# Mamba cross-attention block followed by a gated top-2 mixture-of-experts feed-forward

A Trainium2 kernel in raw Bass, and a series of changes to it. Each change is traced through the code, then its result is given.

The kernel runs a software pipeline over `NB` = 4 batches, as bodies -1 to 4, where one body prepares the next batch, scans the current one and does the feed-forward of the previous one. Each body has `GB` = 32 slots, and the tables `JOBS`, `READS` and `STEPS` say in which slot each compute engine issues the work they list. The tensor engine puts its results into three rotating PSUM banks `wk`, counted by `filled` and `drained`; the vector engine scans state pairs through the four-slot `ring`; the scalar engine does activations and the pool weights and sums. SP moves nearly all DRAM data. Semaphores alone order the engines, with thresholds computed from the batch, chunk and group.

## The inputs

The reference program's inputs, by name, type and shape:

~~~text
x: float32 [4, 512, 512]
ctx_1024: float32 [4, 512, 256]
g_xattn: float32 [1]
g_ffn: float32 [1]
L0_xattn_in_proj_w: float32 [512, 256]
L0_xattn_conv_w: float32 [512, 4]
L0_xattn_conv_b: float32 [512]
L0_xattn_x_proj_w: float32 [48, 512]
L0_xattn_dt_proj_w: float32 [512, 16]
L0_xattn_dt_proj_b: float32 [512]
L0_xattn_A_log: float32 [512, 16]
L0_xattn_D: float32 [512]
L0_ffn_gate_w: float32 [8, 512]
L0_ffn_wd: float32 [8, 128, 512]
L0_ffn_bd: float32 [8, 128]
L0_ffn_wu: float32 [8, 512, 128]
L0_ffn_bu: float32 [8, 512]
L0_ffn_ws_d: float32 [128, 512]
L0_ffn_bs_d: float32 [128]
L0_ffn_ws_u: float32 [512, 128]
L0_ffn_bs_u: float32 [512]
~~~

## The kernel

This version passes the check below.

~~~python
from contextlib import ExitStack
import concourse.bass as bass
from concourse import mybir
ALU = mybir.AluOpType
ACT = mybir.ActivationFunctionType
F32 = mybir.dt.float32
BF16 = mybir.dt.bfloat16
U32 = mybir.dt.uint32
P = 128
NB = 4
L = 512
DM = 512
DCTX = 256
KC = DCTX // P
NW = DM // P
NS = 16
PAIR = 2
NG = NS // PAIR
GB = NW * NG
R = 16
TAPS = 4
PADDED = TAPS - 1 + L
NX = 8
NE = NX + 1
NT = L // P
RING = 4
LAG = 2
LOW = 64
EPS = 1e-5
DMA = 16
PARTS = 3
NC = PARTS * NX
POOL_CONSTS = 8 + PARTS + NX
PICK_STEPS = 7
ROUTE_STEPS = 20
JOBS = {
    "y": [1, 9, 17, 25],
    "dt": [3, 11, 19, 27],
    "in_proj": [1, 9, 17, 21],
    "x_proj": [25],
    "mean": [3],
    "var": [5],
    "down": [5, 7, 8, 10, 11, 12, 13, 14, 15],
    "scale": [8],
    "logits": [9],
    "comb": [12],
    "mix": [13, 14, 15, 16, 16, 17, 18, 18],
    "up": [20, 22, 24, 28],
}
READS = {
    "y": [3, 11, 19, 27],
    "dt": [4.5, 12.5, 20.5, 28.5],
    "in_proj": [2.5, 10.5, 18.5, 22.5],
    "x_proj": [26.5],
    "mean": [4.5],
    "var": [6.5],
    "down": [7.5, 8.5, 9.5, 12.5, 13.5, 14.5, 15.5, 16.5, 17.5],
    "scale": [9.5],
    "logits": [10.5],
    "comb": [13.5],
    "mix": [14.5, 15.5, 16.5, 17.5, 17.5, 18.5, 19.5, 19.5],
    "up": [22.5, 24.5, 26.5, 30.5],
}
STEPS = {
    "start_up": [18, 21, 23, 26],
    "skip": [1.5, 9.5, 17.5, 25.5],
    "conv": [3.5, 11.5, 19.5, 22.5],
    "fix": [5.5, 13.5, 21.5, 29.5],
    "shares": [11.5],
    "add": [1, 5, 7, 9, 13, 15, 17, 21, 23, 25, 29, 31],
    "share_exp": [11.5],
    "square": [5.5],
    "silu_z": [4.5, 12.5, 20.5, 28.5],
    "silu_u": [4.5, 12.5, 20.5, 23.5],
    "gelu": [13.5, 16.5, 18.5],
}
PROLOGUE = {
    ("job", "in_proj"): [0, 1, 2, 3], ("job", "x_proj"): [6],
    ("step", "in_proj"): [1.5, 2.5, 3.5, 4.5], ("step", "x_proj"): [7],
    ("step", "conv"): [2.5, 3.5, 4.5, 5.5], ("step", "silu_u"): [3, 4, 5, 6],
}
UP_SPLIT = 4
GELUS = [(0, UP_SPLIT), (UP_SPLIT, 7), (7, NE)]
PAIRS = NG // 2
def windows_before(b, c):
    return is_int(b, 0) and c > 0 or b_ffn(b) and (b_scan(b) or c == 0)
def takes_part(b, name, k):
    if name == "y":
        return windows_before(b, k)
    if name in ("dt", "fix"):
        return (b_scan(b) or k == NW - 1) and not is_int(b, NB) and not (is_int(b, NB - 1) and k == NW - 1)
    if name == "add":
        return windows_before(b, k // (PAIRS - 1)) if k % (PAIRS - 1) == 0 else b_scan(b)
    if name in ("skip", "silu_z"):
        return b_scan(b)
    if name in ("in_proj", "x_proj", "conv", "silu_u"):
        return b_prep(b)
    return b_ffn(b)
def due(b, time, *tables):
    if is_int(b, -1):
        tables = [{name: PROLOGUE.get((kind, name), table[name]) for name in table}
                  for kind, table in (("job" if table is JOBS else "step", table) for table in tables)]
    return [(name, k) for table in tables for name in table for k, t in enumerate(table[name])
            if t == time and takes_part(b, name, k)]
def is_int(b, value):
    return isinstance(b, int) and b == value
def b_prep(b):
    return not (isinstance(b, int) and b >= NB - 1)
def b_ffn(b):
    return not (isinstance(b, int) and b <= 0)
def b_scan(b):
    return not (isinstance(b, int) and (b < 0 or b == NB))
def jobs_of_body(b):
    return [job for slot in range(GB) for job in due(b, slot, JOBS)]
BEFORE_FIRST = len(jobs_of_body(-1))
BEFORE_FULL = BEFORE_FIRST + len(jobs_of_body(0))
PER_FULL = len(jobs_of_body(1))
WORK_BANKS = 3
assert PER_FULL % WORK_BANKS == 0, PER_FULL
ORDER = {b: jobs_of_body(b) for b in range(-1, NB + 1)}
BEFORE = {-1: 0, 0: BEFORE_FIRST, NB: BEFORE_FULL + (NB - 2) * PER_FULL + len(ORDER[NB - 1])}
BEFORE.update({b: BEFORE_FULL + (b - 1) * PER_FULL for b in range(1, NB)})
def work(b, name, k=0):
    if isinstance(b, int):
        j = BEFORE[b] + ORDER[b].index((name, k))
        return j % WORK_BANKS, j // WORK_BANKS + 1
    j = BEFORE_FULL - PER_FULL + ORDER[1].index((name, k))
    return j % WORK_BANKS, b * (PER_FULL // WORK_BANKS) + (j // WORK_BANKS + 1)
def mamba_moe_kernel(nc, x, xT, ctxT, g_xattn, g_ffn, in_wT, conv_w, conv_b, xp_wT, dt_wT, dt_b, A_log, D,
                     gate_wT, wdT, bdT, wuT, bu, ws_dT, bs_d, ws_uT, bs_u, out):
    bc_dram = nc.dram_tensor("bc_scratch", (NB, 2 * NS, L), F32, kind="Internal").ap()
    x2_dram = nc.dram_tensor("x2_scratch", (NB, DM, L), F32, kind="Internal").ap()
    with ExitStack() as ctx:
        def sb(name, shape, dt=F32):
            return ctx.enter_context(nc.sbuf_tensor(name, shape, dt))
        def sem(name):
            return ctx.enter_context(nc.semaphore(name))
        decay = ctx.enter_context(nc.psum_tensor("decay", [P, 2, PAIR, L], F32))
        du = ctx.enter_context(nc.psum_tensor("du", [P, L], F32))
        wk = ctx.enter_context(nc.psum_tensor("wk", [P, WORK_BANKS, L], F32))
        in_w = sb("in_w", [P, KC, DM])
        xp_w = sb("xp_w", [P, NW, R + 2 * NS])
        rows_w = sb("rows_w", [LOW + NC + 1, DM])
        dt_w, b_up = rows_w[0:R, :], rows_w[LOW:LOW + NC + 1, :]
        gate_w = sb("gate_w", [P, NW, NX])
        w_down = sb("w_down", [P, NW, NE, P])
        w_up = sb("w_up", [P, NE, DM])
        conv_taps = sb("conv_taps", [P, NW, TAPS])
        conv_bias = sb("conv_bias", [P, NW])
        dt_bias = sb("dt_bias", [P, NW])
        d_skip = sb("d_skip", [P, NW])
        b_down = sb("b_down", [P, NE])
        a_neg = sb("a_neg", [P, NW, NS])
        gates = sb("gates", [P, 2])
        ident = sb("ident", [P, P])
        sel = sb("sel", [NC, NX], BF16)
        expert_no = sb("expert_no", [P, NX])
        consts = sb("consts", [P, 4])
        eps, minus_half, minus_one, one_of_dm = (consts[:, k:k + 1] for k in range(4))
        mean_w = one_of_dm.broadcast_to([P, P])
        ctx_in = sb("ctx_in", [P, KC, L])
        xpad = sb("xpad", [P, TAPS - 1 + L])
        sp_w = xpad[:, TAPS - 1:]
        u = sb("u", [P, NW + 1, L])
        rows_in = sb("rows_in", [LOW + NC + 1, L])
        x_dbl, combT = rows_in[0:R + 2 * NS, :], rows_in[LOW:LOW + NC + 1, :]
        comb_parts = sb("comb_parts", [NC, L], BF16)
        sp_e = sb("sp_e", [P, L])
        sp_l = sb("sp_l", [P, L])
        delta = sb("delta", [P, 2, L])
        bc = sb("bc", [P, NG, 2, PAIR, L])
        z = sb("z", [P, 2, L])
        z_stat = sb("z_stat", [P, 6])
        z_mv = sb("z_mv", [P, 2])
        z_ln = sb("z_ln", [P, 4])
        ring = sb("ring", [P, RING, PAIR, L])
        pair_sum = sb("pair_sum", [P, 2, PAIR, L])
        x_res = sb("x_res", [P, L])
        x2 = sb("x2", [P, NW, L])
        xc = sb("xc", [P, NW, L])
        rstd = sb("rstd", [P, L])
        h = sb("h", [P, NE, L])
        squares = h[:, NE - NW:NE, :]
        logit = sb("logit", [P, NT, NX])
        rstd_col = sb("rstd_col", [P, NT, 1])
        top = sb("top", [P, NT, NX])
        top_no = sb("top_no", [P, NT, NX], U32)
        top_f = sb("top_f", [P, NT, 2])
        share = sb("share", [P, 4, NT, 1])
        pick = sb("pick", [P, 3, NT, NX])
        part16 = sb("part16", [P, NT, NX], BF16)
        parts = sb("parts", [P, NT, PARTS, NX])
        x_out = sb("x_out", [P, 2, L])
        in_w_loaded = sem("in_w_loaded")
        ssm_loaded = sem("ssm_loaded")
        ffn_loaded = sem("ffn_loaded")
        pool_consts = sem("pool_consts")
        dve_consts = sem("dve_consts")
        act_consts = sem("act_consts")
        ctx_loaded = sem("ctx_loaded")
        z_loaded = [sem(f"z_loaded{k}") for k in range(2)]
        res_loaded = sem("res_loaded")
        u_copied = sem("u_copied")
        xdbl_stored = sem("xdbl_stored")
        b_loaded = [sem(f"b_loaded{k}") for k in range(NG)]
        c_loaded = [sem(f"c_loaded{k}") for k in range(NG)]
        x2_stored = sem("x2_stored")
        x2_loaded = [sem(f"x2_loaded{k}") for k in range(2)]
        out_stored = [sem(f"out_stored{k}") for k in range(2)]
        filled = [sem(f"filled{k}") for k in range(WORK_BANKS)]
        drained = [sem(f"drained{k}") for k in range(WORK_BANKS)]
        u_ready = sem("u_ready")
        softplus = sem("softplus")
        sp_fix = sem("sp_fix")
        sp_sum = sem("sp_sum")
        delta_ready = sem("delta_ready")
        du_ready = sem("du_ready")
        exp_ready = sem("exp_ready")
        outer_ready = sem("outer_ready")
        scanned = sem("scanned")
        weighted = sem("weighted")
        skipped = sem("skipped")
        paired = sem("paired")
        pair_added = sem("pair_added")
        conv_step = sem("conv_step")
        z_stats = sem("z_stats")
        z_scale = sem("z_scale")
        siluz_ready = sem("siluz_ready")
        gated = sem("gated")
        x2_ready = sem("x2_ready")
        squared = sem("squared")
        rstd_ready = sem("rstd_ready")
        route_step = sem("route_step")
        route_exp = sem("route_exp")
        gelu_done = sem("gelu_done")
        passed = sem("passed")
        block = ctx.enter_context(nc.Block())
        N_SSM = 8
        N_FFN = 9 + PARTS
        def wait(eng, s, value):
            if not isinstance(value, int) or value > 0:
                eng.wait_ge(s, value)
        def wait_filled(eng, b, name, k=0):
            bank, n = work(b, name, k)
            eng.wait_ge(filled[bank], n)
            return bank
        def wait_drained(eng, b, name, k=0):
            bank, n = work(b, name, k)
            eng.wait_ge(drained[bank], n)
        def apart(eng):
            eng.sem_inc(passed, 1)
        def padded(b, c):
            if not is_int(b, -1):
                return xpad[:]
            return h[:].rearrange("p k l -> p (k l)")[:, c * PADDED:(c + 1) * PADDED]
        def u_place(c):
            return NW if c == NW - 1 else c
        def u_there(eng, b, c):
            if c == NW - 1:
                eng.wait_ge(u_copied, DMA * (b + 1))
            else:
                eng.wait_ge(u_ready, NW * b + c + 1)
        def each_batch(eng, body):
            body(-1)
            body(0)
            with eng.Fori(1, NB - 1) as b:
                body(b)
            body(NB - 1)
            body(NB)
        @block.sync
        def _(sp):
            def load_z(bb, c):
                wait(sp, gated, NW * bb + c - 1)
                apart(sp)
                sp.dma_start(z[:, c % 2, :], x[bb, c * P:(c + 1) * P, :]).then_inc(z_loaded[c % 2], DMA)
            def load_bc(m, g):
                wait(sp, outer_ready, GB * (m - 1) + GB - NG + g + 1)
                wait(sp, weighted, GB * (m - 1) + GB - NG + g + 1)
                apart(sp)
                for k, s in ((0, b_loaded[g]), (1, c_loaded[g])):
                    rows = bc_dram[m, k * NS + PAIR * g:k * NS + PAIR * g + PAIR, :].rearrange("n l -> (n l)")
                    sp.dma_start(bc[:, g, k].rearrange("p n l -> p (n l)"),
                                 rows.rearrange("(o f) -> o f", o=1).broadcast_to([P, PAIR * L])).then_inc(s, DMA)
            def reload_x2(m, d):
                wait(sp, x2_stored, DMA * (m + 1))
                wait(sp, out_stored[d % 2], DMA * (2 * m + d // 2 + 1))
                apart(sp)
                sp.dma_start(x_out[:, d % 2, :], x2_dram[m, d * P:(d + 1) * P, :]).then_inc(x2_loaded[d % 2], DMA)
            def store_out(b, m, d):
                wait_drained(sp, b, "up", d)
                apart(sp)
                sp.dma_start(out[m, d * P:(d + 1) * P, :], x_out[:, d % 2, :]).then_inc(out_stored[d % 2], DMA)
            for k in range(2):
                sp.sem_inc(out_stored[k], DMA)
            sp.dma_start(ctx_in[:], ctxT[0].rearrange("(k p) l -> p k l", p=P)).then_inc(ctx_loaded, DMA)
            sp.dma_start(in_w[:], in_wT.rearrange("(k p) e -> p k e", p=P)).then_inc(in_w_loaded, DMA)
            sp.dma_start(conv_taps[:], conv_w).then_inc(ssm_loaded, DMA)
            sp.dma_start(conv_bias[:], conv_b).then_inc(ssm_loaded, DMA)
            sp.dma_start(xp_w[:], xp_wT.rearrange("(c p) k -> p c k", p=P)).then_inc(ssm_loaded, DMA)
            sp.dma_start(dt_w, dt_wT).then_inc(ssm_loaded, DMA)
            sp.dma_start(dt_bias[:], dt_b).then_inc(ssm_loaded, DMA)
            sp.dma_start(a_neg[:], A_log).then_inc(ssm_loaded, DMA)
            sp.dma_start(d_skip[:], D).then_inc(ssm_loaded, DMA)
            sp.dma_start(gates[:, 0:1], g_xattn.rearrange("(o f) -> o f", o=1).broadcast_to([P, 1])).then_inc(ssm_loaded, DMA)
            load_z(0, 0)
            sp.dma_start(gates[:, 1:2], g_ffn.rearrange("(o f) -> o f", o=1).broadcast_to([P, 1])).then_inc(ffn_loaded, DMA)
            sp.dma_start(gate_w[:], gate_wT.rearrange("(k p) x -> p k x", p=P)).then_inc(ffn_loaded, DMA)
            sp.dma_start(w_down[:, :, 0:NX, :], wdT.rearrange("(k p) x j -> p k x j", p=P)).then_inc(ffn_loaded, DMA)
            sp.dma_start(w_down[:, :, NX, :], ws_dT.rearrange("(k p) j -> p k j", p=P)).then_inc(ffn_loaded, DMA)
            sp.dma_start(w_up[:, 0:NX, :], wuT).then_inc(ffn_loaded, DMA)
            sp.dma_start(w_up[:, NX, :], ws_uT).then_inc(ffn_loaded, DMA)
            sp.dma_start(b_down[:, 0:NX], bdT).then_inc(ffn_loaded, DMA)
            sp.dma_start(b_down[:, NX:NE], bs_d.rearrange("(p o) -> p o", o=1)).then_inc(ffn_loaded, DMA)
            for k in range(PARTS):
                sp.dma_start(b_up[k * NX:(k + 1) * NX, :], bu).then_inc(ffn_loaded, DMA)
            sp.dma_start(b_up[NC:NC + 1, :], bs_u.rearrange("(o d) -> o d", o=1)).then_inc(ffn_loaded, DMA)
            def copy_u(b):
                wait(sp, gated, NW * b)
                sp.wait_ge(u_ready, NW * (b + 1))
                apart(sp)
                sp.dma_start(u[:, NW, :], u[:, NW - 1, :]).then_inc(u_copied, DMA)
            def body(b):
                m = b - 1
                for c in range(NW):
                    if b_scan(b) and c == 1:
                        copy_u(b)
                    if b_ffn(b) and c == 3:
                        reload_x2(m, 2)
                        store_out(b, m, 1)
                        reload_x2(m, 3)
                    if b_scan(b):
                        if not (is_int(b, NB - 1) and c == NW - 1):
                            load_z(b + (c + 1) // NW, (c + 1) % NW) if c < NW - 1 else load_z(b + 1, 0)
                        wait(sp, x2_ready, NW * b + c)
                        apart(sp)
                        sp.dma_start(x_res[:], xT[b, c * P:(c + 1) * P, :]).then_inc(res_loaded, DMA)
                    if b_ffn(b) and c == 0:
                        wait(sp, x2_ready, NW * (m + 1))
                        apart(sp)
                        sp.dma_start(x2_dram[m].rearrange("(k p) l -> p k l", p=P), x2[:]).then_inc(x2_stored, DMA)
                    if b_ffn(b) and c == 1:
                        reload_x2(m, 0)
                        reload_x2(m, 1)
                    if b_ffn(b) and c == 2:
                        store_out(b, m, 0)
                    if b_prep(b) and c == 3:
                        wait_drained(sp, b, "x_proj")
                        apart(sp)
                        sp.dma_start(bc_dram[b + 1], x_dbl[R:R + 2 * NS, :]).then_inc(xdbl_stored, DMA)
                        sp.wait_ge(xdbl_stored, DMA * (b + 2))
                        for g in range(NG):
                            load_bc(b + 1, g)
                            if b_ffn(b) and g == 3:
                                store_out(b, m, 2)
                            if b_ffn(b) and g == 6:
                                store_out(b, m, 3)
                    elif b_ffn(b) and c == 3:
                        store_out(b, m, 2)
                        store_out(b, m, 3)
            each_batch(sp, body)
            for k in range(2):
                sp.wait_ge(out_stored[k], DMA * (2 * NB + 1))
        @block.gpsimd
        def _(pool):
            made = [0]
            def link(ins):
                made[0] += 1
                ins.then_inc(pool_consts, 1)
                pool.wait_ge(pool_consts, made[0])
            link(nc.gpsimd.memset(ident[:], 0.0))
            link(nc.gpsimd.affine_select(out=ident[:], in_=ident[:], compare_op=ALU.not_equal, fill=1.0, base=0,
                                         pattern=[[-1, P]], channel_multiplier=1))
            link(nc.gpsimd.memset(combT, 1.0))
            link(nc.gpsimd.memset(sel[:], 0.0))
            for k in range(PARTS):
                link(nc.gpsimd.affine_select(out=sel[:], in_=sel[:], compare_op=ALU.not_equal, fill=1.0, base=-k * NX,
                                             pattern=[[-1, NX]], channel_multiplier=1))
            for k, value in enumerate((EPS, -0.5, -1.0, 1.0 / DM)):
                link(nc.gpsimd.memset(consts[:, k:k + 1], value))
            for k in range(NX):
                link(nc.gpsimd.memset(expert_no[:, k:k + 1], float(k)))
            assert made[0] == POOL_CONSTS
            def softplus_sum(w, par):
                pool.wait_ge(softplus, 3 * w + 3)
                pool.wait_ge(sp_fix, 2 * w + 2)
                nc.gpsimd.tensor_tensor(sp_l[:], sp_l[:], sp_w, ALU.add).then_inc(sp_sum, 1)
                pool.wait_ge(sp_sum, w + 1)
                nc.gpsimd.tensor_tensor(delta[:, par, :], delta[:, par, :], sp_l[:], ALU.add).then_inc(delta_ready, 1)
            def z_affine(w):
                pool.wait_ge(z_stats, 2 * w + 2)
                wait(pool, siluz_ready, w)
                nc.gpsimd.tensor_tensor(z_ln[:, 0:1], z_mv[:, 1:2], eps, ALU.add)
                nc.gpsimd.tensor_tensor(z_ln[:, 1:2], z_mv[:, 0:1], minus_one, ALU.mult).then_inc(z_scale, 1)
                pool.wait_ge(z_scale, 3 * w + 1)
                nc.gpsimd.tensor_tensor(z_ln[:, 2:3], z_ln[:, 0:1], minus_half, ALU.pow).then_inc(z_scale, 1)
                pool.wait_ge(z_scale, 3 * w + 2)
                nc.gpsimd.tensor_tensor(z_ln[:, 3:4], z_ln[:, 1:2], z_ln[:, 2:3], ALU.mult).then_inc(z_scale, 1)
            def add_to_first(b, k):
                pair = PAIRS * (NW * b + k // (PAIRS - 1)) + k % (PAIRS - 1)
                pool.wait_ge(paired, pair + (k % (PAIRS - 1) > 0))
                nc.gpsimd.tensor_tensor(pair_sum[:, 0], pair_sum[:, 0], pair_sum[:, 1], ALU.add).then_inc(pair_added, 1)
            def residual(w, c):
                pool.wait_ge(gated, w + 1)
                pool.wait_ge(res_loaded, DMA * (w + 1))
                nc.gpsimd.tensor_tensor(x2[:, c, :], x2[:, c, :], x_res[:], ALU.add).then_inc(x2_ready, 1)
            def body(b):
                for slot in range(GB):
                    c, g = slot // NG, slot % NG
                    w = NW * b + c
                    for name, k in due(b, slot, STEPS, READS):
                        if name == "add":
                            add_to_first(b, k)
                        if name == "y":
                            residual(NW * b + k - 1, (k - 1) % NW)
                    if b_scan(b):
                        i = GB * b + slot
                        if g == 1:
                            z_affine(w)
                        pool.wait_ge(scanned, i + 1)
                        if c == 0:
                            pool.wait_ge(c_loaded[g], DMA * (b + 1))
                        nc.gpsimd.tensor_tensor(ring[:, slot % RING], ring[:, slot % RING], bc[:, g, 1],
                                                ALU.mult).then_inc(weighted, 1)
                    for name, k in due(b, slot + 0.5, STEPS, READS):
                        if name == "fix":
                            softplus_sum(NW * b + k + 1, (k + 1) % 2)
            each_batch(pool, body)
        @block.scalar
        def _(act):
            act.wait_ge(ssm_loaded, DMA * N_SSM)
            nc.scalar.activation(a_neg[:], a_neg[:], ACT.Exp).then_inc(act_consts, 1)
            nc.scalar.activation(gates[:, 0:1], gates[:, 0:1], ACT.Tanh).then_inc(act_consts, 1)
            act.wait_ge(pool_consts, POOL_CONSTS)
            act.wait_ge(dve_consts, 2)
            def exps(b, c, g):
                w, i = NW * b + c, GB * b + NG * c + g
                if g == 0:
                    act.wait_ge(delta_ready, w + 1)
                wait(act, scanned, i - 1)
                for n in range(PAIR):
                    last = nc.scalar.activation(decay[:, g % 2, n, 1:L], delta[:, c % 2, 1:L], ACT.Exp,
                                                scale=a_neg[:, c, PAIR * g + n:PAIR * g + n + 1])
                last.then_inc(exp_ready, 1)
            def load_ctx(m):
                act.wait_ge(u_ready, NW * m)
                apart(act)
                nc.scalar.dma_start(ctx_in[:], ctxT[m].rearrange("(k p) l -> p k l", p=P)).then_inc(ctx_loaded, DMA)
            def in_proj_out(b, c):
                bank = wait_filled(act, b, "in_proj", c)
                if not is_int(b, -1):
                    act.wait_ge(conv_step, (TAPS - 1) * (NW * (b + 1) + c))
                    act.wait_ge(sp_sum, NW * b + c + 1)
                nc.scalar.activation(padded(b, c)[:, TAPS - 1:], wk[:, bank, :], ACT.Copy)
                if not is_int(b, -1):
                    if c == NW - 1:
                        act.wait_ge(u_copied, DMA * (b + 1))
                    else:
                        act.wait_ge(skipped, NW * b + c + 1)
                nc.scalar.activation(u[:, c, :], wk[:, bank, :], ACT.Identity, scale=conv_taps[:, c, TAPS - 1:TAPS],
                                     bias=conv_bias[:, c:c + 1]).then_inc(drained[bank], 1)
            def silu_u(b, c):
                act.wait_ge(conv_step, (TAPS - 1) * (NW * (b + 1) + c + 1))
                nc.scalar.activation(u[:, c, :], u[:, c, :], ACT.Silu).then_inc(u_ready, 1)
            def silu_z(b, c):
                w = NW * b + c
                act.wait_ge(z_scale, 3 * w + 3)
                nc.scalar.activation(z[:, c % 2, :], z[:, c % 2, :], ACT.Silu, scale=z_ln[:, 2:3],
                                     bias=z_ln[:, 3:4]).then_inc(siluz_ready, 1)
            def dt_softplus(b, c):
                w, cn = NW * b + c + 1, (c + 1) % NW
                bank = wait_filled(act, b, "dt", c)
                wait(act, sp_fix, 2 * w)
                wait(act, softplus, 3 * w)
                nc.scalar.activation(sp_e[:], wk[:, bank, :], ACT.Abs, bias=dt_bias[:, cn:cn + 1]).then_inc(softplus, 1)
                wait(act, du_ready, w - 1)
                wait(act, exp_ready, NG * (w - 1))
                nc.scalar.activation(delta[:, cn % 2, :], wk[:, bank, :], ACT.Relu, bias=dt_bias[:, cn:cn + 1]).then_inc(drained[bank], 1)
                act.wait_ge(softplus, 3 * w + 1)
                nc.scalar.activation(sp_e[:], sp_e[:], ACT.Exp, scale=-1.0).then_inc(softplus, 1)
                act.wait_ge(softplus, 3 * w + 2)
                wait(act, delta_ready, w)
                nc.scalar.activation(sp_l[:], sp_e[:], ACT.Ln, bias=1.0).then_inc(softplus, 1)
            def what_is_due(b, time):
                m = b - 1
                for name, k in due(b, time, READS, STEPS):
                    if name == "in_proj":
                        in_proj_out(b, k)
                    if name == "x_proj":
                        bank = wait_filled(act, b, name)
                        wait(act, xdbl_stored, DMA * (b + 1))
                        nc.scalar.activation(x_dbl, wk[0:R + 2 * NS, bank, :], ACT.Copy).then_inc(drained[bank], 1)
                    if name == "dt":
                        dt_softplus(b, k)
                    if name == "var":
                        bank = wait_filled(act, b, name)
                        nc.scalar.activation(rstd[:], wk[:, bank, :], ACT.Ln, bias=eps).then_inc(drained[bank], 1)
                        wait_drained(act, b, name)
                        nc.scalar.activation(rstd[:], rstd[:], ACT.Exp, scale=-0.5).then_inc(rstd_ready, 1)
                    if name == "comb":
                        bank = wait_filled(act, b, name)
                        nc.scalar.activation(combT[0:NC, :], wk[0:NC, bank, :], ACT.Copy)
                        nc.scalar.activation(comb_parts[:], wk[0:NC, bank, :], ACT.Copy).then_inc(drained[bank], 1)
                    if name == "share_exp":
                        act.wait_ge(route_step, ROUTE_STEPS * m + 5)
                        nc.scalar.activation(share[:, 1], share[:, 0], ACT.Exp).then_inc(route_exp, 1)
                    if name == "square":
                        wait_drained(act, b, "mean")
                        wait(act, out_stored[(NW - 1) % 2], DMA * (2 * m + 1))
                        nc.scalar.activation(squares, xc[:], ACT.Square).then_inc(squared, 1)
                    if name == "silu_z":
                        silu_z(b, k)
                    if name == "silu_u":
                        silu_u(b, k)
                        if is_int(b, -1) and k == NW - 1:
                            load_ctx(1)
                    if name == "gelu":
                        first, end = GELUS[k]
                        for j in range(max(first, end - 3), end):
                            wait_drained(act, b, "down", j)
                        for j in range(first, end):
                            last = nc.scalar.activation(h[:, j, :], h[:, j, :], ACT.Gelu, bias=b_down[:, j:j + 1])
                        last.then_inc(gelu_done, 1)
            def body(b):
                if b_prep(b) and not is_int(b, -1) and not is_int(b, 0):
                    load_ctx(b + 1)
                for slot in range(GB):
                    what_is_due(b, slot)
                    if b_scan(b):
                        if slot < GB - 1:
                            exps(b, (slot + 1) // NG, (slot + 1) % NG)
                        elif not is_int(b, NB - 1):
                            exps(b + 1, 0, 0)
                    what_is_due(b, slot + 0.5)
                if is_int(b, -1):
                    exps(0, 0, 0)
                if is_int(b, 0):
                    act.wait_ge(ffn_loaded, DMA * N_FFN)
                    nc.scalar.activation(gates[:, 1:2], gates[:, 1:2], ACT.Tanh).then_inc(act_consts, 1)
            each_batch(act, body)
        @block.vector
        def _(dve):
            nc.vector.memset(xpad[:, 0:TAPS - 1], 0.0)
            for c in range(NW):
                nc.vector.memset(padded(-1, c)[:, 0:TAPS - 1], 0.0)
            nc.vector.memset(decay[:, :, :, 0:1], 0.0).then_inc(dve_consts, 1)
            dve.wait_ge(act_consts, 1)
            nc.vector.tensor_scalar(a_neg[:], a_neg[:], -1.0, None, ALU.mult).then_inc(dve_consts, 1)
            def delta_u(b, c):
                w = NW * b + c
                dve.wait_ge(delta_ready, w + 1)
                u_there(dve, b, c)
                wait(dve, outer_ready, NG * w)
                nc.vector.tensor_tensor(du[:], delta[:, c % 2, :], u[:, u_place(c), :], ALU.mult).then_inc(du_ready, 1)
                dve.wait_ge(du_ready, w + 1)
            def group(b, c, g):
                i = GB * b + NG * c + g
                slot = (NG * c + g) % RING
                if c == 0:
                    dve.wait_ge(b_loaded[g], DMA * (b + 1))
                wait(dve, paired, (GB // 2) * b + (NG * c + g - RING) // 2 + 1)
                nc.vector.tensor_tensor(ring[:, slot], du[:, None, :].broadcast_to([P, PAIR, L]), bc[:, g, 0],
                                        ALU.mult).then_inc(outer_ready, 1)
                dve.wait_ge(outer_ready, i + 1)
                dve.wait_ge(exp_ready, i + 1)
                states = ring[:, slot].rearrange("p n l -> p (n l)")
                nc.vector.tensor_tensor_scan(states, decay[:, g % 2].rearrange("p n l -> p (n l)"), states, 0.0,
                                             ALU.mult, ALU.add).then_inc(scanned, 1)
            def skip(b, c):
                w, slot = NW * b + c, NG * c % RING
                dve.wait_ge(weighted, NG * w + 1)
                nc.vector.scalar_tensor_tensor(ring[:, slot, 0, :], u[:, u_place(c), :], d_skip[:, c:c + 1],
                                               ring[:, slot, 0, :], ALU.mult, ALU.add).then_inc(skipped, 1)
            def add_pair(b, k):
                slot, c, r = k % RING, k // NG, k // 2 % PAIRS
                if r == 0:
                    if windows_before(b, c):
                        wait_filled(dve, b, "y", c)
                elif r > 1:
                    dve.wait_ge(pair_added, (PAIRS - 1) * (NW * b + c) + r - 1)
                dve.wait_ge(weighted, GB * b + k + 2)
                if k % NG == 0:
                    dve.wait_ge(skipped, NW * b + k // NG + 1)
                nc.vector.tensor_tensor(pair_sum[:, min(r, 1)], ring[:, slot], ring[:, slot + 1], ALU.add).then_inc(paired, 1)
            def conv(b, c):
                wait_drained(dve, b, "in_proj", c)
                for k in range(TAPS - 1):
                    nc.vector.scalar_tensor_tensor(u[:, c, :], padded(b, c)[:, k:k + L], conv_taps[:, c, k:k + 1], u[:, c, :],
                                                   ALU.mult, ALU.add).then_inc(conv_step, 1)
                    if k < TAPS - 2:
                        dve.wait_ge(conv_step, (TAPS - 1) * (NW * (b + 1) + c) + k + 1)
            def stats_z(b, c):
                w = NW * b + c
                dve.wait_ge(z_loaded[c % 2], DMA * (2 * b + c // 2 + 1))
                wait(dve, z_scale, 3 * w)
                nc.vector.bn_stats(z_stat[:], z[:, c % 2, :]).then_inc(z_stats, 1)
                dve.wait_ge(z_stats, 2 * w + 1)
                apart(dve)
                nc.vector.bn_aggr(z_mv[:], z_stat[:]).then_inc(z_stats, 1)
            def gate(b, k):
                w, c = NW * b + k - 1, (k - 1) % NW
                bank = wait_filled(dve, b, "y", k)
                dve.wait_ge(siluz_ready, w + 1)
                if not is_int(b, 0) and k > 0:
                    dve.wait_ge(x2_stored, DMA * b)
                nc.vector.scalar_tensor_tensor(x2[:, c, :], wk[:, bank, :], gates[:, 0:1], z[:, c % 2, :], ALU.mult,
                                               ALU.mult).then_inc(drained[bank], 1)
                wait_drained(dve, b, "y", k)
                dve.sem_inc(gated, 1)
            def softplus_fix(b, c):
                w = NW * b + c + 1
                dve.wait_ge(softplus, 3 * w + 2)
                if b_prep(b):
                    dve.wait_ge(conv_step, (TAPS - 1) * (NW * (b + 1) + c + 1))
                nc.vector.tensor_scalar(sp_w, sp_e[:], 1.0, -1.0, ALU.add, ALU.add).then_inc(sp_fix, 1)
                dve.wait_ge(sp_fix, 2 * w + 1)
                nc.vector.scalar_tensor_tensor(sp_w, sp_w, -1.0, sp_e[:], ALU.mult, ALU.add).then_inc(sp_fix, 1)
            def centre(b):
                bank = wait_filled(dve, b, "mean")
                nc.vector.tensor_tensor(xc[:], x2[:], wk[:, bank, None, :].broadcast_to([P, NW, L]),
                                        ALU.subtract).then_inc(drained[bank], 1)
                wait_drained(dve, b, "mean")
            def down_out(b, k):
                bank = wait_filled(dve, b, "down", k)
                if k == 0:
                    dve.wait_ge(rstd_ready, b)
                nc.vector.tensor_tensor(h[:, k, :], wk[:, bank, :], rstd[:], ALU.mult).then_inc(drained[bank], 1)
            def over_experts(t):
                return t.broadcast_to([P, NT, NX])
            def linker(b, done):
                steps = [done]
                def link(ins):
                    steps[0] += 1
                    ins.then_inc(route_step, 1)
                    dve.wait_ge(route_step, ROUTE_STEPS * (b - 1) + steps[0])
                return link, steps
            def scale_out(b):
                bank = wait_filled(dve, b, "scale")
                nc.vector.tensor_copy(rstd_col[:].rearrange("p t o -> p (t o)"), wk[:, bank, 0:NT]).then_inc(drained[bank], 1)
            def pick_experts(b):
                link, steps = linker(b, 0)
                bank = wait_filled(dve, b, "logits")
                nc.vector.tensor_copy(logit[:].rearrange("p t x -> p (t x)"), wk[:, bank, 0:NT * NX]).then_inc(drained[bank], 1)
                wait_drained(dve, b, "logits")
                wait_drained(dve, b, "scale")
                link(nc.vector.tensor_tensor(logit[:], logit[:], rstd_col[:].broadcast_to([P, NT, NX]), ALU.mult))
                apart(dve)
                for t in range(NT):
                    last = nc.vector.max(top[:, t, :], logit[:, t, :])
                link(last)
                apart(dve)
                for t in range(NT):
                    last = nc.vector.max_index(top_no[:, t, :], top[:, t, :], logit[:, t, :])
                link(last)
                link(nc.vector.tensor_copy(top_f[:], top_no[:, :, 0:2]))
                link(nc.vector.tensor_tensor(share[:, 0], top[:, :, 1:2], top[:, :, 0:1], ALU.subtract))
                numbers = expert_no[:, None, :].broadcast_to([P, NT, NX])
                link(nc.vector.tensor_tensor(pick[:, 0], numbers, over_experts(top_f[:, :, 0:1]), ALU.is_equal))
                link(nc.vector.tensor_tensor(pick[:, 1], numbers, over_experts(top_f[:, :, 1:2]), ALU.is_equal))
                assert steps[0] == PICK_STEPS
            def shares(b):
                link, steps = linker(b, PICK_STEPS)
                dve.wait_ge(route_exp, b)
                link(nc.vector.tensor_scalar(share[:, 2], share[:, 1], 1.0, None, ALU.add))
                link(nc.vector.reciprocal(share[:, 2], share[:, 2]))
                link(nc.vector.tensor_tensor(share[:, 3], share[:, 1], share[:, 2], ALU.mult))
                link(nc.vector.tensor_tensor(pick[:, 0], pick[:, 0], over_experts(share[:, 2]), ALU.mult))
                link(nc.vector.tensor_tensor(pick[:, 1], pick[:, 1], over_experts(share[:, 3]), ALU.mult))
                link(nc.vector.tensor_tensor(pick[:, 2], pick[:, 0], pick[:, 1], ALU.add))
                link(nc.vector.tensor_copy(part16[:], pick[:, 2]))
                link(nc.vector.tensor_copy(parts[:, :, 0, :], part16[:]))
                link(nc.vector.tensor_tensor(pick[:, 2], pick[:, 2], parts[:, :, 0, :], ALU.subtract))
                link(nc.vector.tensor_copy(part16[:], pick[:, 2]))
                link(nc.vector.tensor_copy(parts[:, :, 1, :], part16[:]))
                link(nc.vector.tensor_tensor(parts[:, :, 2, :], pick[:, 2], parts[:, :, 1, :], ALU.subtract))
                link(nc.vector.tensor_copy(top_f[:, :, 0:1], share[:, 0]))
                assert steps[0] == ROUTE_STEPS
            def mix(b, k):
                m = b - 1
                bank = wait_filled(dve, b, "mix", k)
                dve.wait_ge(gelu_done, len(GELUS) * m + [k < end for _, end in GELUS].index(True) + 1)
                nc.vector.tensor_tensor(h[:, k, :], h[:, k, :], wk[:, bank, :], ALU.mult).then_inc(drained[bank], 1)
            def up_out(b, d):
                m = b - 1
                bank = wait_filled(dve, b, "up", d)
                dve.wait_ge(x2_loaded[d % 2], DMA * (2 * m + d // 2 + 1))
                nc.vector.scalar_tensor_tensor(x_out[:, d % 2, :], wk[:, bank, :], gates[:, 1:2], x_out[:, d % 2, :],
                                               ALU.mult, ALU.add).then_inc(drained[bank], 1)
            def what_is_due(b, time):
                for name, k in due(b, time, READS, STEPS):
                    if name == "y":
                        gate(b, k)
                    if name == "skip":
                        skip(b, k)
                    if name == "conv":
                        conv(b, k)
                    if name == "fix":
                        softplus_fix(b, k)
                    if name == "mean":
                        centre(b)
                    if name == "down":
                        down_out(b, k)
                    if name == "scale":
                        scale_out(b)
                    if name == "logits":
                        pick_experts(b)
                    if name == "shares":
                        shares(b)
                    if name == "mix":
                        mix(b, k)
                    if name == "up":
                        up_out(b, k)
            def body(b):
                for slot in range(GB):
                    c, g = slot // NG, slot % NG
                    what_is_due(b, slot)
                    if b_scan(b):
                        if g == 0:
                            delta_u(b, c)
                        group(b, c, g)
                        if g == 0:
                            stats_z(b, c)
                    if slot % 2 == 0:
                        k = slot - LAG
                        if k >= 0 and b_scan(b):
                            add_pair(b, k)
                        elif k < 0 and b_ffn(b):
                            add_pair(b - 1, GB + k)
                    what_is_due(b, slot + 0.5)
                if is_int(b, 0):
                    dve.wait_ge(act_consts, 3)
            dve.wait_ge(act_consts, 2)
            each_batch(dve, body)
        @block.tensor
        def _(pe):
            pe.wait_ge(in_w_loaded, DMA)
            def job(b, name, k):
                m = b - 1
                bank, n = work(b, name, k)
                wait(pe, drained[bank], n - 1)
                o = wk[:, bank, :]
                if name == "y":
                    pe.wait_ge(pair_added, (PAIRS - 1) * (NW * b + k))
                    for j in range(PAIR):
                        last = nc.tensor.matmul(o, ident[:], pair_sum[:, 0, j, :], start=j == 0, stop=j == PAIR - 1)
                if name == "in_proj":
                    if k == 0:
                        pe.wait_ge(ctx_loaded, DMA * (b + 2))
                    for j in range(KC):
                        last = nc.tensor.matmul(o, in_w[:, j, k * P:(k + 1) * P], ctx_in[:, j, :], start=j == 0, stop=j == KC - 1)
                if name == "x_proj":
                    if is_int(b, -1):
                        pe.wait_ge(ssm_loaded, DMA * N_SSM)
                        pe.wait_ge(pool_consts, POOL_CONSTS)
                    for j in range(NW):
                        pe.wait_ge(u_ready, NW * (b + 1) + j + 1)
                        last = nc.tensor.matmul(o[0:R + 2 * NS, :], xp_w[:, j, :], u[:, j, :], start=j == 0, stop=j == NW - 1)
                if name == "dt":
                    if k == NW - 1:
                        wait_drained(pe, b, "x_proj")
                    kn = (k + 1) % NW
                    last = nc.tensor.matmul(o, dt_w[:, kn * P:(kn + 1) * P], x_dbl[0:R, :], start=True, stop=True)
                if name == "mean":
                    pe.wait_ge(x2_ready, NW * b)
                    for j in range(NW):
                        last = nc.tensor.matmul(o, mean_w, x2[:, j, :], start=j == 0, stop=j == NW - 1)
                if name == "var":
                    pe.wait_ge(squared, m + 1)
                    for j in range(NW):
                        last = nc.tensor.matmul(o, mean_w, squares[:, j, :], start=j == 0, stop=j == NW - 1)
                if name == "scale":
                    pe.wait_ge(rstd_ready, m + 1)
                    for t in range(NT):
                        last = nc.tensor.matmul(o[:, t:t + 1], rstd[:, t * P:(t + 1) * P], ident[:, 0:1], start=True, stop=True)
                if name == "logits":
                    for t in range(NT):
                        for j in range(NW):
                            last = nc.tensor.matmul(o[:, t * NX:(t + 1) * NX], xc[:, j, t * P:(t + 1) * P], gate_w[:, j, :],
                                                    start=j == 0, stop=j == NW - 1)
                if name == "comb":
                    pe.wait_ge(route_step, ROUTE_STEPS * b)
                    for t in range(NT):
                        last = nc.tensor.transpose(o[0:NC, t * P:(t + 1) * P],
                                                   parts[:, t].rearrange("p i x -> p (i x)"), ident[:])
                if name == "down":
                    if k == 0:
                        wait_drained(pe, b, "mean")
                    for j in range(NW):
                        last = nc.tensor.matmul(o, w_down[:, j, k, :], xc[:, j, :], start=j == 0, stop=j == NW - 1)
                if name == "mix":
                    if k == 0:
                        wait_drained(pe, b, "comb")
                    last = nc.tensor.matmul(o, sel[:, k:k + 1].broadcast_to([NC, P]), comb_parts[:], start=True, stop=True)
                if name == "up":
                    if k == 0:
                        wait_mixed(b, bank, UP_SPLIT, NX)
                        pe.wait_ge(gelu_done, len(GELUS) * b)
                    for j in range(UP_SPLIT, NE):
                        last = nc.tensor.matmul(o, w_up[:, j, k * P:(k + 1) * P], h[:, j, :], start=False, stop=j == NE - 1)
                last.then_inc(filled[bank], 1)
            def wait_mixed(b, bank, first, end):
                last = [k for k in range(first, end) if work(b, "mix", k)[0] != bank]
                if last:
                    wait_drained(pe, b, "mix", last[-1])
            def start_up(b, k):
                bank, n = work(b, "up", k)
                wait(pe, drained[bank], n - 1)
                if k == 0:
                    wait_mixed(b, bank, 0, UP_SPLIT)
                nc.tensor.matmul(wk[:, bank, :], b_up[:, k * P:(k + 1) * P], combT, start=True, stop=False)
                for j in range(UP_SPLIT):
                    nc.tensor.matmul(wk[:, bank, :], w_up[:, j, k * P:(k + 1) * P], h[:, j, :], start=False, stop=False)
            def body(b):
                for slot in range(GB):
                    for name, k in due(b, slot, JOBS, STEPS):
                        if name == "start_up":
                            start_up(b, k)
                        elif name in JOBS:
                            job(b, name, k)
                if is_int(b, 0):
                    pe.wait_ge(ffn_loaded, DMA * N_FFN)
            each_batch(pe, body)
_INS = ['x', 'xT', 'ctxT', 'g_xattn', 'g_ffn', 'in_wT', 'conv_w', 'conv_b', 'xp_wT', 'dt_wT', 'dt_b', 'A_log', 'D',
        'gate_wT', 'wdT', 'bdT', 'wuT', 'bu', 'ws_dT', 'bs_d', 'ws_uT', 'bs_u']
def kernel(x, ctx_1024, g_xattn, g_ffn, L0_xattn_in_proj_w, L0_xattn_conv_w, L0_xattn_conv_b, L0_xattn_x_proj_w,
           L0_xattn_dt_proj_w, L0_xattn_dt_proj_b, L0_xattn_A_log, L0_xattn_D, L0_ffn_gate_w, L0_ffn_wd, L0_ffn_bd,
           L0_ffn_wu, L0_ffn_bu, L0_ffn_ws_d, L0_ffn_bs_d, L0_ffn_ws_u, L0_ffn_bs_u):
    import numpy as np
    import concourse.bacc as bacc
    from concourse.bass_utils import run_bass_kernel_spmd
    def by_partition(t):
        t = np.asarray(t)
        return np.swapaxes(t.reshape((NW, P) + t.shape[1:]), 0, 1)
    laid = {
        'x': x, 'xT': np.transpose(x, (0, 2, 1)), 'ctxT': np.transpose(ctx_1024, (0, 2, 1)),
        'g_xattn': g_xattn, 'g_ffn': g_ffn, 'in_wT': np.transpose(L0_xattn_in_proj_w),
        'conv_w': by_partition(L0_xattn_conv_w), 'conv_b': by_partition(L0_xattn_conv_b), 'xp_wT': np.transpose(L0_xattn_x_proj_w),
        'dt_wT': np.transpose(L0_xattn_dt_proj_w), 'dt_b': by_partition(L0_xattn_dt_proj_b), 'A_log': by_partition(L0_xattn_A_log),
        'D': by_partition(L0_xattn_D), 'gate_wT': np.transpose(L0_ffn_gate_w), 'wdT': np.transpose(L0_ffn_wd, (2, 0, 1)),
        'bdT': np.transpose(L0_ffn_bd), 'wuT': np.transpose(L0_ffn_wu, (2, 0, 1)), 'bu': L0_ffn_bu,
        'ws_dT': np.transpose(L0_ffn_ws_d), 'bs_d': L0_ffn_bs_d, 'ws_uT': np.transpose(L0_ffn_ws_u),
        'bs_u': L0_ffn_bs_u,
    }
    nc = bacc.Bacc("TRN2", target_bir_lowering=False, num_devices=1)
    arrays, args = {}, []
    for name in _INS:
        a = np.ascontiguousarray(laid[name])
        arrays[f"in_{name}"] = a
        args.append(nc.dram_tensor(f"in_{name}", a.shape, mybir.dt.from_np(a.dtype), kind="ExternalInput").ap())
    out = nc.dram_tensor("out_T", (NB, DM, L), F32, kind="ExternalOutput").ap()
    mamba_moe_kernel(nc, *args, out)
    r = run_bass_kernel_spmd(nc, [arrays], core_ids=[0])
    return np.ascontiguousarray(np.transpose(r.results[0]["out_T"], (0, 2, 1)))
~~~

## The check

Each version is built for the chip and then run in the instruction-level simulator with its race detector on. The run must end, and the outputs must be finite and agree with the reference within bounds. A version can fail by a data race (a PSUM bank conflict among them), a semaphore race, a deadlock, NaN or inf, wrong values, a read of memory that it has not written, or a refusal by the build. The simulator fills memory that was never written with NaN and refuses most reads of bytes that still belong to an earlier tile.

## Change 1, to the kernel above

~~~diff
--- before.py
+++ after.py
@@ -732,7 +732,8 @@
             each_batch(dve, body)
         @block.tensor
         def _(pe):
-            pe.wait_ge(in_w_loaded, DMA)
+            pe.wait_ge(ssm_loaded, DMA * N_SSM)
+            pe.wait_ge(pool_consts, POOL_CONSTS)
             def job(b, name, k):
                 m = b - 1
                 bank, n = work(b, name, k)
@@ -748,11 +749,8 @@
                     for j in range(KC):
                         last = nc.tensor.matmul(o, in_w[:, j, k * P:(k + 1) * P], ctx_in[:, j, :], start=j == 0, stop=j == KC - 1)
                 if name == "x_proj":
-                    if is_int(b, -1):
-                        pe.wait_ge(ssm_loaded, DMA * N_SSM)
-                        pe.wait_ge(pool_consts, POOL_CONSTS)
+                    pe.wait_ge(u_ready, NW * (b + 2))
                     for j in range(NW):
-                        pe.wait_ge(u_ready, NW * (b + 1) + j + 1)
                         last = nc.tensor.matmul(o[0:R + 2 * NS, :], xp_w[:, j, :], u[:, j, :], start=j == 0, stop=j == NW - 1)
                 if name == "dt":
                     if k == NW - 1:
~~~

The tensor engine now opens with waits on `ssm_loaded` and `pool_consts` in place of `in_w_loaded`, and `x_proj` waits once for all of a batch's `u_ready` counts rather than chunk by chunk. Two things are to be checked: whether `in_w` has fully landed before the first `in_proj` matmul reads it, and whether `u_ready` reaches `NW * (b + 2)` without depending on that `x_proj`.

`in_w` is written by one SP DMA, issued just ahead of the eight loads that add 16 each to `ssm_loaded`; no wait names `in_w_loaded` any more. The tensor engine waits for `DMA * N_SSM` = 128, which takes every increment of all eight, `conv_taps` among them. `in_w` and `conv_taps` both have 128 partitions outermost. The Trainium skill's page "DMA: Bandwidth & Descriptors" states that such a transfer uses all 16 engines and that an engine's increment lands only after every earlier write from that engine. The 16 increments of `conv_taps` thus stand behind all of `in_w`. SP issues these loads before any wait, and the pool reaches `POOL_CONSTS` = 19 alone.

`silu_u` adds one to `u_ready` per chunk, so chunk 3 of body `b` brings it to `NW * (b + 2)`. That chunk needs `conv`, and before it `in_proj` 3, issued in slot 21 (3 in the prologue), ahead of `x_proj` in slot 25 (6). Only the last matmul of `x_proj` adds to `filled[bank]`, so no engine can be waiting on the three now held back.

Verdict: it passes the check.

Result: the version passed the check.

## Change 2, to the kernel above

~~~diff
--- before.py
+++ after.py
@@ -540,8 +540,6 @@
         @block.vector
         def _(dve):
             nc.vector.memset(xpad[:, 0:TAPS - 1], 0.0)
-            for c in range(NW):
-                nc.vector.memset(padded(-1, c)[:, 0:TAPS - 1], 0.0)
             nc.vector.memset(decay[:, :, :, 0:1], 0.0).then_inc(dve_consts, 1)
             dve.wait_ge(act_consts, 1)
             nc.vector.tensor_scalar(a_neg[:], a_neg[:], -1.0, None, ALU.mult).then_inc(dve_consts, 1)
@@ -584,7 +582,7 @@
             def conv(b, c):
                 wait_drained(dve, b, "in_proj", c)
                 for k in range(TAPS - 1):
-                    nc.vector.scalar_tensor_tensor(u[:, c, :], padded(b, c)[:, k:k + L], conv_taps[:, c, k:k + 1], u[:, c, :],
+                    nc.vector.scalar_tensor_tensor(u[:, c, :], xpad[:, k:k + L], conv_taps[:, c, k:k + 1], u[:, c, :],
                                                    ALU.mult, ALU.add).then_inc(conv_step, 1)
                     if k < TAPS - 2:
                         dve.wait_ge(conv_step, (TAPS - 1) * (NW * (b + 1) + c) + k + 1)
~~~

The change makes `conv` read `xpad` in every batch and drops the memsets of the `padded(-1, c)` margins, leaving `in_proj_out` as it was. Two things are to be checked: whether `xpad[:, TAPS - 1:]` holds chunk `c` of `in_proj` whenever `conv` reads it, body -1 included, and whether each chunk's data there outlasts `conv`'s last tap.

In body -1 `in_proj_out` writes `padded(b, c)[:, TAPS - 1:]`, and for that body `padded` returns a 515-column slice of `h`. The other writers of `xpad` are the memset of columns 0 to 2, `in_proj_out` from body 0 on, and `softplus_fix` through `sp_w`. In body -1 the only `fix` that takes part is `k` = 3 at time 29.5, while `conv(-1, 0)` is due at 2.5. Its wait on `drained` shows that chunk 0 is in `h`, yet its first tap reads `xpad[:, 0:512]`, of which 3 columns are written and 509 are not. The first place fails there.

From body 0 on the second place holds: `in_proj_out` waits for all three `conv_step` counts of the chunk before, and `softplus_fix` waits for those of its own chunk `c` while a batch is being prepared. In body -1 no chunk is ever in `xpad`.

The vector engine therefore reads unwritten memory at the prologue's first tap. On a chip, leftover bytes would enter `u`.

Verdict: it reads memory that it has not written, or goes out of bounds.

Result: the version read memory that it had not written, or went out of bounds.

~~~text
RuntimeError: Attempt to read data for sbuf tensor xpad (id: 24) accessed memory that's partially uninitialized
~~~

## Change 3, to the kernel above

~~~diff
--- before.py
+++ after.py
@@ -511,8 +511,6 @@
                         silu_z(b, k)
                     if name == "silu_u":
                         silu_u(b, k)
-                        if is_int(b, -1) and k == NW - 1:
-                            load_ctx(1)
                     if name == "gelu":
                         first, end = GELUS[k]
                         for j in range(max(first, end - 3), end):
@@ -521,8 +519,10 @@
                             last = nc.scalar.activation(h[:, j, :], h[:, j, :], ACT.Gelu, bias=b_down[:, j:j + 1])
                         last.then_inc(gelu_done, 1)
             def body(b):
-                if b_prep(b) and not is_int(b, -1) and not is_int(b, 0):
-                    load_ctx(b + 1)
+                if b_prep(b) and not is_int(b, -1):
+                    act.wait_ge(u_ready, NW * (b + 1))
+                    apart(act)
+                    nc.scalar.dma_start(ctx_in[:], ctxT[b + 1].rearrange("(k p) l -> p k l", p=P)).then_inc(ctx_loaded, DMA)
                 for slot in range(GB):
                     what_is_due(b, slot)
                     if b_scan(b):
~~~

The load of `ctxT[1]` moves from after the prologue's last `silu_u` to the start of `body(0)`, where one inlined form now serves every batch that prepares a successor. Two things are to be checked: whether all `in_proj` matmuls reading `ctx_in` have finished when the wait on `u_ready` lets the DMA overwrite it, and whether `ctx_loaded` reaches `DMA * (b + 2)` without a circular wait.

`ctx_in` is read by the four `in_proj` matmul groups of a body. Each chunk then passes through `filled`, `in_proj_out`, `drained`, three `conv_step` counts and `silu_u`, which adds one to `u_ready`. The wait for `NW * (b + 1)` asks for 4, 8 and 12 at `b` = 0, 1 and 2, which is every chunk up to the end of body `b - 1`. All matmuls that read the old context have finished when the DMA starts.

SP's load of `ctxT[0]` brings `ctx_loaded` to 16, and the load in `body(b)` brings it to `DMA * (b + 2)`, the value `in_proj` chunk 0 of that body waits for. In body 0 the scalar engine reaches the load after `exps(0, 0, 0)`, which waits for `delta_ready` 1. That count comes through `dt` chunk 3, issued in slot 27 of body -1, then `dt_softplus`, `softplus_fix` and `softplus_sum` of the same body. In bodies 1 and 2 the preceding `exps(b, 0, 0)` needs `delta_ready` `4b + 1` and `scanned` `32b - 1`, both from body `b - 1`. The waiting `in_proj` stands in slot 1 of body `b`, so no circle forms.

Verdict: it passes the check.

Result: the version passed the check.

## Change 4, on top of change 1

~~~diff
--- before.py
+++ after.py
@@ -19,7 +19,6 @@
 GB = NW * NG
 R = 16
 TAPS = 4
-PADDED = TAPS - 1 + L
 NX = 8
 NE = NX + 1
 NT = L // P
@@ -191,7 +190,6 @@
         part16 = sb("part16", [P, NT, NX], BF16)
         parts = sb("parts", [P, NT, PARTS, NX])
         x_out = sb("x_out", [P, 2, L])
-        in_w_loaded = sem("in_w_loaded")
         ssm_loaded = sem("ssm_loaded")
         ffn_loaded = sem("ffn_loaded")
         pool_consts = sem("pool_consts")
@@ -235,7 +233,7 @@
         gelu_done = sem("gelu_done")
         passed = sem("passed")
         block = ctx.enter_context(nc.Block())
-        N_SSM = 8
+        N_SSM = 9
         N_FFN = 9 + PARTS
         def wait(eng, s, value):
             if not isinstance(value, int) or value > 0:
@@ -249,10 +247,6 @@
             eng.wait_ge(drained[bank], n)
         def apart(eng):
             eng.sem_inc(passed, 1)
-        def padded(b, c):
-            if not is_int(b, -1):
-                return xpad[:]
-            return h[:].rearrange("p k l -> p (k l)")[:, c * PADDED:(c + 1) * PADDED]
         def u_place(c):
             return NW if c == NW - 1 else c
         def u_there(eng, b, c):
@@ -283,17 +277,15 @@
                                  rows.rearrange("(o f) -> o f", o=1).broadcast_to([P, PAIR * L])).then_inc(s, DMA)
             def reload_x2(m, d):
                 wait(sp, x2_stored, DMA * (m + 1))
-                wait(sp, out_stored[d % 2], DMA * (2 * m + d // 2 + 1))
+                wait(sp, out_stored[d % 2], DMA * (2 * m + d // 2))
                 apart(sp)
                 sp.dma_start(x_out[:, d % 2, :], x2_dram[m, d * P:(d + 1) * P, :]).then_inc(x2_loaded[d % 2], DMA)
             def store_out(b, m, d):
                 wait_drained(sp, b, "up", d)
                 apart(sp)
                 sp.dma_start(out[m, d * P:(d + 1) * P, :], x_out[:, d % 2, :]).then_inc(out_stored[d % 2], DMA)
-            for k in range(2):
-                sp.sem_inc(out_stored[k], DMA)
             sp.dma_start(ctx_in[:], ctxT[0].rearrange("(k p) l -> p k l", p=P)).then_inc(ctx_loaded, DMA)
-            sp.dma_start(in_w[:], in_wT.rearrange("(k p) e -> p k e", p=P)).then_inc(in_w_loaded, DMA)
+            sp.dma_start(in_w[:], in_wT.rearrange("(k p) e -> p k e", p=P)).then_inc(ssm_loaded, DMA)
             sp.dma_start(conv_taps[:], conv_w).then_inc(ssm_loaded, DMA)
             sp.dma_start(conv_bias[:], conv_b).then_inc(ssm_loaded, DMA)
             sp.dma_start(xp_w[:], xp_wT.rearrange("(c p) k -> p c k", p=P)).then_inc(ssm_loaded, DMA)
@@ -359,7 +351,7 @@
                         store_out(b, m, 3)
             each_batch(sp, body)
             for k in range(2):
-                sp.wait_ge(out_stored[k], DMA * (2 * NB + 1))
+                sp.wait_ge(out_stored[k], DMA * 2 * NB)
         @block.gpsimd
         def _(pool):
             made = [0]
@@ -441,16 +433,11 @@
                     last = nc.scalar.activation(decay[:, g % 2, n, 1:L], delta[:, c % 2, 1:L], ACT.Exp,
                                                 scale=a_neg[:, c, PAIR * g + n:PAIR * g + n + 1])
                 last.then_inc(exp_ready, 1)
-            def load_ctx(m):
-                act.wait_ge(u_ready, NW * m)
-                apart(act)
-                nc.scalar.dma_start(ctx_in[:], ctxT[m].rearrange("(k p) l -> p k l", p=P)).then_inc(ctx_loaded, DMA)
             def in_proj_out(b, c):
                 bank = wait_filled(act, b, "in_proj", c)
-                if not is_int(b, -1):
-                    act.wait_ge(conv_step, (TAPS - 1) * (NW * (b + 1) + c))
-                    act.wait_ge(sp_sum, NW * b + c + 1)
-                nc.scalar.activation(padded(b, c)[:, TAPS - 1:], wk[:, bank, :], ACT.Copy)
+                wait(act, conv_step, (TAPS - 1) * (NW * (b + 1) + c))
+                wait(act, sp_sum, NW * b + c + 1)
+                nc.scalar.activation(xpad[:, TAPS - 1:], wk[:, bank, :], ACT.Copy)
                 if not is_int(b, -1):
                     if c == NW - 1:
                         act.wait_ge(u_copied, DMA * (b + 1))
@@ -505,14 +492,12 @@
                         nc.scalar.activation(share[:, 1], share[:, 0], ACT.Exp).then_inc(route_exp, 1)
                     if name == "square":
                         wait_drained(act, b, "mean")
-                        wait(act, out_stored[(NW - 1) % 2], DMA * (2 * m + 1))
+                        wait(act, out_stored[(NW - 1) % 2], DMA * 2 * m)
                         nc.scalar.activation(squares, xc[:], ACT.Square).then_inc(squared, 1)
                     if name == "silu_z":
                         silu_z(b, k)
                     if name == "silu_u":
                         silu_u(b, k)
-                        if is_int(b, -1) and k == NW - 1:
-                            load_ctx(1)
                     if name == "gelu":
                         first, end = GELUS[k]
                         for j in range(max(first, end - 3), end):
@@ -521,8 +506,10 @@
                             last = nc.scalar.activation(h[:, j, :], h[:, j, :], ACT.Gelu, bias=b_down[:, j:j + 1])
                         last.then_inc(gelu_done, 1)
             def body(b):
-                if b_prep(b) and not is_int(b, -1) and not is_int(b, 0):
-                    load_ctx(b + 1)
+                if b_prep(b) and not is_int(b, -1):
+                    act.wait_ge(u_ready, NW * (b + 1))
+                    apart(act)
+                    nc.scalar.dma_start(ctx_in[:], ctxT[b + 1].rearrange("(k p) l -> p k l", p=P)).then_inc(ctx_loaded, DMA)
                 for slot in range(GB):
                     what_is_due(b, slot)
                     if b_scan(b):
@@ -540,8 +527,6 @@
         @block.vector
         def _(dve):
             nc.vector.memset(xpad[:, 0:TAPS - 1], 0.0)
-            for c in range(NW):
-                nc.vector.memset(padded(-1, c)[:, 0:TAPS - 1], 0.0)
             nc.vector.memset(decay[:, :, :, 0:1], 0.0).then_inc(dve_consts, 1)
             dve.wait_ge(act_consts, 1)
             nc.vector.tensor_scalar(a_neg[:], a_neg[:], -1.0, None, ALU.mult).then_inc(dve_consts, 1)
@@ -584,7 +569,7 @@
             def conv(b, c):
                 wait_drained(dve, b, "in_proj", c)
                 for k in range(TAPS - 1):
-                    nc.vector.scalar_tensor_tensor(u[:, c, :], padded(b, c)[:, k:k + L], conv_taps[:, c, k:k + 1], u[:, c, :],
+                    nc.vector.scalar_tensor_tensor(u[:, c, :], xpad[:, k:k + L], conv_taps[:, c, k:k + 1], u[:, c, :],
                                                    ALU.mult, ALU.add).then_inc(conv_step, 1)
                     if k < TAPS - 2:
                         dve.wait_ge(conv_step, (TAPS - 1) * (NW * (b + 1) + c) + k + 1)
~~~

The prologue now stages its convolution input in `xpad` instead of `h`, `in_w` counts in `ssm_loaded`, `out_stored` starts at zero, and the context load is inlined in `body`. Two things are to be checked: whether `in_proj_out` overwrites `xpad` only after its earlier readers finish, with satisfiable waits, and whether `out_stored` thresholds in `reload_x2` and "square" match the required stores for every `m`.

`in_proj_out` now writes `xpad[:, TAPS - 1:]` in every body that prepares a batch; the readers are `conv` and, through `sp_w`, `softplus_fix` and `softplus_sum`. In body -1 its `conv_step` thresholds are 0, 3, 6 and 9, so chunk `c` follows all taps of chunk `c - 1`, and that `conv` waits on another engine only for a drain issued one step earlier. The `sp_sum` thresholds there are -3 to 0, which `wait` drops; the first `softplus_fix` itself waits for `conv_step` 12. Later, chunk `c` needs the sum `w` = `4b + c`, due at 29.5 of the previous body, then 5.5, 13.5 and 21.5, ahead of the writes at 2.5, 10.5, 18.5 and 22.5.

Each half of `x_out` is stored twice per `m`. `reload_x2` asks for `2 * m + d // 2` stores: zero at the start, and for `d` = 2 and 3 also the store of `d - 2`, which SP issues earlier. "square" asks for `2 * m` on parity 1, through chunk 3 of `m - 1`, whose drained `up` ended the reads of `h`. The final waits ask for 8 each. Nine loads give `ssm_loaded` the 144 that both engines await.

Verdict: it passes the check.

Result: the version passed the check.

## Change 5, to the kernel above

~~~diff
--- before.py
+++ after.py
@@ -48,7 +48,7 @@
     "up": [20, 22, 24, 28],
 }
 READS = {
-    "y": [3, 11, 19, 27],
+    "y": [2.5, 10.5, 18.5, 26.5],
     "dt": [4.5, 12.5, 20.5, 28.5],
     "in_proj": [2.5, 10.5, 18.5, 22.5],
     "x_proj": [26.5],
@@ -67,7 +67,7 @@
     "conv": [3.5, 11.5, 19.5, 22.5],
     "fix": [5.5, 13.5, 21.5, 29.5],
     "shares": [11.5],
-    "add": [1, 5, 7, 9, 13, 15, 17, 21, 23, 25, 29, 31],
+    "add": [5, 13, 21, 29],
     "share_exp": [11.5],
     "square": [5.5],
     "silu_z": [4.5, 12.5, 20.5, 28.5],
@@ -82,6 +82,7 @@
 UP_SPLIT = 4
 GELUS = [(0, UP_SPLIT), (UP_SPLIT, 7), (7, NE)]
 PAIRS = NG // 2
+LAST_PAIR = (NG - 2) % RING
 def windows_before(b, c):
     return is_int(b, 0) and c > 0 or b_ffn(b) and (b_scan(b) or c == 0)
 def takes_part(b, name, k):
@@ -89,9 +90,7 @@
         return windows_before(b, k)
     if name in ("dt", "fix"):
         return (b_scan(b) or k == NW - 1) and not is_int(b, NB) and not (is_int(b, NB - 1) and k == NW - 1)
-    if name == "add":
-        return windows_before(b, k // (PAIRS - 1)) if k % (PAIRS - 1) == 0 else b_scan(b)
-    if name in ("skip", "silu_z"):
+    if name in ("skip", "silu_z", "add"):
         return b_scan(b)
     if name in ("in_proj", "x_proj", "conv", "silu_u"):
         return b_prep(b)
@@ -395,9 +394,8 @@
                 nc.gpsimd.tensor_tensor(z_ln[:, 2:3], z_ln[:, 0:1], minus_half, ALU.pow).then_inc(z_scale, 1)
                 pool.wait_ge(z_scale, 3 * w + 2)
                 nc.gpsimd.tensor_tensor(z_ln[:, 3:4], z_ln[:, 1:2], z_ln[:, 2:3], ALU.mult).then_inc(z_scale, 1)
-            def add_to_first(b, k):
-                pair = PAIRS * (NW * b + k // (PAIRS - 1)) + k % (PAIRS - 1)
-                pool.wait_ge(paired, pair + (k % (PAIRS - 1) > 0))
+            def add_second(b, c):
+                pool.wait_ge(paired, PAIRS * (NW * b + c) + 2)
                 nc.gpsimd.tensor_tensor(pair_sum[:, 0], pair_sum[:, 0], pair_sum[:, 1], ALU.add).then_inc(pair_added, 1)
             def residual(w, c):
                 pool.wait_ge(gated, w + 1)
@@ -409,7 +407,7 @@
                     w = NW * b + c
                     for name, k in due(b, slot, STEPS, READS):
                         if name == "add":
-                            add_to_first(b, k)
+                            add_second(b, k)
                         if name == "y":
                             residual(NW * b + k - 1, (k - 1) % NW)
                     if b_scan(b):
@@ -557,7 +555,9 @@
                 slot = (NG * c + g) % RING
                 if c == 0:
                     dve.wait_ge(b_loaded[g], DMA * (b + 1))
-                wait(dve, paired, (GB // 2) * b + (NG * c + g - RING) // 2 + 1)
+                wait(dve, paired, PAIRS * (NW * b + c) + (g - RING) // 2 + 1)
+                if slot == LAST_PAIR and g < RING and windows_before(b, c):
+                    wait_filled(dve, b, "y", c)
                 nc.vector.tensor_tensor(ring[:, slot], du[:, None, :].broadcast_to([P, PAIR, L]), bc[:, g, 0],
                                         ALU.mult).then_inc(outer_ready, 1)
                 dve.wait_ge(outer_ready, i + 1)
@@ -572,15 +572,13 @@
                                                ring[:, slot, 0, :], ALU.mult, ALU.add).then_inc(skipped, 1)
             def add_pair(b, k):
                 slot, c, r = k % RING, k // NG, k // 2 % PAIRS
-                if r == 0:
-                    if windows_before(b, c):
-                        wait_filled(dve, b, "y", c)
-                elif r > 1:
-                    dve.wait_ge(pair_added, (PAIRS - 1) * (NW * b + c) + r - 1)
+                out = [pair_sum[:, 0], pair_sum[:, 1], pair_sum[:, 1], ring[:, slot]][r]
+                if r == 2:
+                    dve.wait_ge(pair_added, NW * b + c + 1)
                 dve.wait_ge(weighted, GB * b + k + 2)
                 if k % NG == 0:
                     dve.wait_ge(skipped, NW * b + k // NG + 1)
-                nc.vector.tensor_tensor(pair_sum[:, min(r, 1)], ring[:, slot], ring[:, slot + 1], ALU.add).then_inc(paired, 1)
+                nc.vector.tensor_tensor(out, ring[:, slot], ring[:, slot + 1], ALU.add).then_inc(paired, 1)
             def conv(b, c):
                 wait_drained(dve, b, "in_proj", c)
                 for k in range(TAPS - 1):
@@ -739,9 +737,15 @@
                 wait(pe, drained[bank], n - 1)
                 o = wk[:, bank, :]
                 if name == "y":
-                    pe.wait_ge(pair_added, (PAIRS - 1) * (NW * b + k))
-                    for j in range(PAIR):
-                        last = nc.tensor.matmul(o, ident[:], pair_sum[:, 0, j, :], start=j == 0, stop=j == PAIR - 1)
+                    parts_of_y = [pair_sum[:, 0], pair_sum[:, 1], ring[:, LAST_PAIR]]
+                    for i, part in enumerate(parts_of_y):
+                        if i == 0:
+                            pe.wait_ge(pair_added, NW * b + k)
+                        else:
+                            pe.wait_ge(paired, PAIRS * (NW * b + k - 1) + i + 2)
+                        for j in range(PAIR):
+                            last = nc.tensor.matmul(o, ident[:], part[:, j, :], start=i == 0 and j == 0,
+                                                    stop=i == len(parts_of_y) - 1 and j == PAIR - 1)
                 if name == "in_proj":
                     if k == 0:
                         pe.wait_ge(ctx_loaded, DMA * (b + 2))
~~~

The `y` job now sums `pair_sum[:, 0]`, `pair_sum[:, 1]` and `ring[:, LAST_PAIR]` on the tensor engine, leaving one pool addition per window, and `READS` places `y` half a slot earlier. Two things are to be checked: whether `ring[:, LAST_PAIR]` stays unchanged until the `y` matmuls have read it, and whether the pool issues `residual`, raising `x2_ready`, at every new `y` time.

`LAST_PAIR` is (8 - 2) % 4 = 2, and the fourth `add_pair` of a window leaves its sum in `ring[:, 2]`. The next writer of that slot is `group` with `g` = 2 of the following window. It first waits for `paired` to cover the whole previous window and then, by `wait_filled(dve, b, "y", c)`, for the `y` matmuls. The same wait precedes the next `add_pair` into `pair_sum[:, 0]`, so the first place holds.

`READS["y"]` is now 2.5, 10.5, 18.5 and 26.5. The pool tests `name == "y"` only in `due(b, slot, STEPS, READS)` at whole slots; its loop at `slot + 0.5` handles only `"fix"`. `residual` is never issued, and it alone increments `x2_ready`.

In body 0 SP reaches `c` = 1 and waits for `x2_ready` 1 for ever. `load_z(0, 3)`, issued at `c` = 2, never comes, so `z_loaded[1]` stays at 16. `stats_z(0, 3)` in slot 24 needs 32 and stops the vector engine. `z_affine(3)` then lacks `z_stats` 8, the scalar engine lacks `scanned`, and `y` chunk 3 lacks `paired` 12. Every engine is stopped.

Verdict: it deadlocks.

Result: the version deadlocked.

~~~text
DeadlockException: Deadlock detected!
simulate(): machine quiescent with 15 timeline(s) still parked — deadlock:
  The program has branches, so an instruction said to be still to come may never run.
  Core 0: SP is stuck at I-117 (EventSemaphore, just before kernel.py:335): x2_ready (Sem157) is 0 and must be >= 1. Nothing found on this core adds to it.
  Core 0: DVE is stuck at I-2273 (EventSemaphore, just before kernel.py:593): z_loaded1 (Sem108) is 16 and must be >= 32. SP I-121 (DMACopy, kernel.py:274) would add 16, but comes 3 instructions after I-117, where SP is stuck; 4 more instructions would add to it.
[cut]
~~~
